# A change to a kernel

A Trainium2 kernel in raw Bass. Each change is traced through the code before it is run; then its result is given, and at the end why.

## The inputs

From the reference program:

~~~python
kernel_name = 'mk_seq_postln_d1_jaxref_r8_7190a7'
_drawn_inputs = setup_inputs
def setup_inputs(seed: int=0):
    np.random.seed(seed)
    _w = jnp.asarray
    def _L0_attn_setup():
        import jax, jax.numpy as jnp
        import numpy as np
        B, T, C, H = (2, 256, 128, 16)
        R = 32
        LORA_SCALE = 0.5
        HD = C // H
        def lora_linear(x, w, b, la, lb):
            return x @ w.T + b + LORA_SCALE * (x @ la.T @ lb.T)
        key = jax.random.key(seed)
        ks = jax.random.split(key, 8)
        std = 0.02
        return {'x': jax.random.normal(ks[0], (B, T, C), jnp.float32), 'w_attn': jax.random.normal(ks[1], (3 * C, C), jnp.float32) * std, 'b_attn': jnp.zeros((3 * C,), jnp.float32), 'la_attn': jax.random.normal(ks[2], (R, C), jnp.float32) * std, 'lb_attn': jax.random.normal(ks[3], (3 * C, R), jnp.float32) * std, 'w_proj': jax.random.normal(ks[4], (C, C), jnp.float32) * std, 'b_proj': jnp.zeros((C,), jnp.float32), 'la_proj': jax.random.normal(ks[5], (R, C), jnp.float32) * std, 'lb_proj': jax.random.normal(ks[6], (C, R), jnp.float32) * std}
    _L0_attn_in = _L0_attn_setup()
    def _L0_ffn_setup():
        import jax, jax.numpy as jnp
        import numpy as np
        NUM_EXPERTS = 8
        TOP_K = 2
        B, T, D, F = (4, 256, 128, 352)
        key = jax.random.key(seed)
        ks = jax.random.split(key, 5)
        return {'x': jax.random.normal(ks[0], (B, T, D), dtype=jnp.float32), 'router_w': jax.random.normal(ks[1], (D, NUM_EXPERTS), dtype=jnp.float32) * 0.02, 'gate_proj': jax.random.normal(ks[2], (NUM_EXPERTS, D, F), dtype=jnp.float32) * 0.02, 'up_proj': jax.random.normal(ks[3], (NUM_EXPERTS, D, F), dtype=jnp.float32) * 0.02, 'down_proj': jax.random.normal(ks[4], (NUM_EXPERTS, F, D), dtype=jnp.float32) * 0.02}
    _L0_ffn_in = _L0_ffn_setup()
    _d = {'L0_attn_x': _L0_attn_in['x'], 'L0_attn_w_attn': _L0_attn_in['w_attn'], 'L0_attn_b_attn': _L0_attn_in['b_attn'], 'L0_attn_la_attn': _L0_attn_in['la_attn'], 'L0_attn_lb_attn': _L0_attn_in['lb_attn'], 'L0_attn_w_proj': _L0_attn_in['w_proj'], 'L0_attn_b_proj': _L0_attn_in['b_proj'], 'L0_attn_la_proj': _L0_attn_in['la_proj'], 'L0_attn_lb_proj': _L0_attn_in['lb_proj'], 'L0_ffn_router_w': _L0_ffn_in['router_w'], 'L0_ffn_gate_proj': _L0_ffn_in['gate_proj'], 'L0_ffn_up_proj': _L0_ffn_in['up_proj'], 'L0_ffn_down_proj': _L0_ffn_in['down_proj']}
    _x0 = _d['L0_attn_x']
    _d['L0_attn_x'] = jax.random.normal(jax.random.fold_in(jax.random.key(seed), 1), (4, 512, 128), dtype=_x0.dtype)
    del _x0
    return _d
def setup_inputs(seed=0):
    import zlib
    import numpy as np
    out = dict(_drawn_inputs(seed))
    spreads = {'L0_attn_b_attn': (0.0, 0.398), 'L0_attn_b_proj': (0.0, 0.1)}
    factors = {'L0_attn_w_attn': 8.0,
     'L0_attn_la_attn': 8.0,
     'L0_attn_lb_attn': 8.0,
     'L0_attn_la_proj': 8.0,
     'L0_attn_lb_proj': 8.0,
     'L0_ffn_router_w': 8.0,
     'L0_ffn_gate_proj': 8.0,
     'L0_ffn_up_proj': 8.0,
     'L0_ffn_down_proj': 8.0}
    for name, (base, spread) in spreads.items():
        noise = np.random.default_rng([zlib.crc32(name.encode()), seed]).standard_normal(out[name].shape)
        drawn = base * np.exp(spread * noise) if base else spread * noise
        out[name] = jnp.asarray(drawn.astype(out[name].dtype))
    for name, factor in factors.items():
        out[name] = (out[name] * factor).astype(out[name].dtype)
    return out
~~~

## The kernel

This version passes the check below. Parts that the changes do not touch are left out, as marked.

~~~python
from contextlib import ExitStack
import math
import concourse.bass as bass
from concourse import mybir
ALU = mybir.AluOpType
ACT = mybir.ActivationFunctionType
F32 = mybir.dt.float32
BF16 = mybir.dt.bfloat16
I32 = mybir.dt.int32
U32 = mybir.dt.uint32
AX_X = mybir.AxisListType.X
P = 128
def causal_attention_then_top2_experts(
    nc: bass.Bass,
    x: bass.AP, w_attn: bass.AP, b_attn: bass.AP, la_attn: bass.AP, lb_attn: bass.AP,
    w_proj: bass.AP, b_proj: bass.AP, la_proj: bass.AP, lb_proj: bass.AP,
    router_w: bass.AP, gate_proj: bass.AP, up_proj: bass.AP, down_proj: bass.AP,
    out: bass.AP, parts_scratch: bass.AP, rows_scratch: bass.AP, chosen_scratch: bass.AP,
):
    B, T, C = x.shape
# ... lines 21 to 24 left out
    SCALE = float(D) ** -0.5
# ... lines 26 to 28 left out
    F = gate_proj.shape[2]
    TOKENS = B * T
# ... lines 31 to 41 left out
    FC = [(c, min(P, F - c)) for c in range(0, F, P)]
    NFC = len(FC)
    REGION = TOKENS + 2 * P
    MAX_TILES = TOKENS // P
    ET = (2 * TOKENS + E * (P - 1)) // P
    def sure_tiles(batches):
        return -(-(2 * batches * T - E * (P - 1)) // P)
    TILES_FROM = (0, sure_tiles(B - 2), sure_tiles(B - 1), ET)
    PHASES = len(TILES_FROM) - 1
    OLD_TILES = (2 * (B - 1) * T + E * (P - 1)) // P
    LISTS = 2 * E
    ROW = C + 2
# ... lines 54 to 60 left out
    with ExitStack() as ctx:
# ... lines 62 to 80 left out
        identf = sb("identf", [P, P])
        identb = sb("identb", [P, P], BF16)
        before = sb("before", [P, P], BF16)
# ... lines 84 to 159 left out
        counts = sb("counts", [P, PHASES, E])
# ... lines 161 to 170 left out
        ends = sb("ends", [P, LISTS])
        tile_no = sb("tile_no", [P, ET, 1])
        past = reuse((ET - TILES_FROM[PHASES - 1]) * LISTS)
        pastn = reuse((ET - TILES_FROM[PHASES - 1]) * LISTS)
        expert_f = sb("expert_f", [P, ET])
        first_f = sb("first_f", [P, ET])
        behind = sb("behind", [P, ET])
        expert_of = sb("expert_of", [P, ET], I32)
        row_of = sb("row_of", [P, ET], I32)
        fill_f = sb("fill_f", [P, E])
        fill_row = sb("fill_row", [P, E], I32)
        region_f = sb("region_f", [P, E])
        fill = sb("fill", [P, 2, ROW])
        GUW = sb("GUW", [P, E, 2, F])
        DW = sb("DW", [P, E, NFC, C])
        up_front = GUW[:, 0:E // 2].rearrange("p e w f -> p (e w f)")
        up_back = GUW[:, E // 2:E].rearrange("p e w f -> p (e w f)")
        down_flat = DW[:, :, :, :].rearrange("p e k c -> p (e k c)")
        early_parts, late_parts = parts_in(early[:, 0:2 * PARTS * T]), parts_in(down_flat[:, 0:2 * PARTS * T])
        parts = [early_parts[:, 0], early_parts[:, 1], late_parts[:, 0], late_parts[:, 1]]
        values = up_front[:, 0:B * T].rearrange("p (b t) -> p b t", b=B)
        qk = up_back[:, 0:4 * T].rearrange("p (b s t) -> p b s t", b=2, s=2)
        taken = [0]
# ... lines 194 to 203 stand in the diff
        xg, ys = old_stacks(Qs, ET, ROW), old_stacks(Ks, ET, C)
        back_halves = [stack[:, QPB * (B - 1):G].rearrange("p g c t -> p (g c t)").bitcast(F32)
                       .rearrange("p (b j t c) -> p b j t c", b=B // 2, j=2, t=TB) for stack in (Qs, Ks)]
        def back(b, j, t0=0, t1=TB):
            return back_halves[b % 2][:, b // 2, j, t0:t1]
        slot = [pb(f"slot{i}", [P, 2 * T]) for i in range(3)]
        pvo = pb("pvo", [P, T])
        misc = pb("misc", [P, T])
        def bank(b):
            return misc[:, :] if b < B - 1 else slot[2][:, T:2 * T]
        lb_loaded, w_loaded, la_loaded, late_loaded, bqk_loaded = sem("lb_loaded"), sem("w_loaded"), sem("la_loaded"), sem("late_loaded"), sem("bqk_loaded")
        x_loaded = [sem(f"x_loaded{b}") for b in range(B)]
        consts_ready, ident_ready, ident0, mask_ready = sem("consts_ready"), sem("ident_ready"), sem("ident0"), sem("mask_ready")
        ones_ready, masks_loaded = sem("ones_ready"), sem("masks_loaded")
        ones_loaded = [sem(f"ones_loaded{b}") for b in range(B)]
        weights_full, weights_out = sem("weights_full"), sem("weights_out")
        xT_full, xT_out = sem("xT_full"), sem("xT_out")
        q_full, k_full, v_full = sem("q_full"), sem("k_full"), sem("v_full")
        qk_out, v_out = sem("qk_out"), sem("v_out")
        split_rest, values_out = sem("split_rest"), sem("values_out")
        late_rest, late_mid = sem("late_rest"), sem("late_mid")
        high_out, mid_out, low_out = ([sem(f"{part}_out{s}") for s in range(2)] for part in ("high", "mid", "low"))
        stacks_loaded = [sem(f"stacks_loaded{b}") for b in range(B)]
# ... lines 227 to 243 left out
        shift1_ready, residual_done, prefix_read = sem("shift1_ready"), sem("residual_done"), sem("prefix_read")
# ... lines 245 to 248 left out
        tables_ready = [sem(f"tables_ready{p}") for p in range(PHASES)]
# ... lines 250 to 252 left out
        xgT_full, xgT_ready = sem("xgT_full"), sem("xgT_ready")
        gate_full, gu_full, silu_done, h_ready = sem("gate_full"), sem("gu_full"), sem("silu_done"), sem("h_ready")
        weights_ready, y_full, ys_ready = sem("weights_ready"), sem("y_full"), sem("ys_ready")
# ... lines 256 to 268 left out
        def s_view(n, i, at):
            return slot[n][:, :].rearrange("p (c k) -> p c k", c=2)[:, :, at:at + (i + 1) * HALF]
        def t_view(u, n):
            kb, _, heads = T_UNITS[u]
            return slot[n][:, :].rearrange("p (a c k) -> p a c k", a=2, k=[512, 512, 256, 128][kb])[:, :, 0:heads // 2, 0:PW[kb]]
# ... lines 274 to 280 left out
        PIECES = ((0, 1, 0, FIRST_CHANNELS), (1, QPB, FIRST_CHANNELS, P))
        KEYS_HIGH = sum(part == 0 for part in K_PARTS)
        def stack_rows(eng, b, s, part):
            for e in range(PRODUCTS):
                if (Q_PARTS, K_PARTS)[s][e] == part:
                    eng.dma_start((Qs, Ks)[s][e:P:BLOCK, QPB * b:QPB * (b + 1)].rearrange("p g c t -> p (g c t)"),
                                  parts[b][:, s, part, :]).then_inc(stacks_loaded[b], 16)
        def first_rows(eng, s, part, piece, loaded):
            g0, g1, n0, n1 = PIECES[piece]
            for e in range(PRODUCTS):
                if (Q_PARTS, K_PARTS)[s][e] == part:
                    eng.dma_start((Qs, Ks)[s][e:P:BLOCK, g0:g1].rearrange("p g c t -> p (g c t)"),
                                  parts[0][n0:n1, s, part, :]).then_inc(loaded, 16)
        def wait_first_group(eng):
            eng.wait_ge(first_loaded, 16 * (2 * PRODUCTS - KEYS_HIGH))
            eng.wait_ge(keys_loaded[0], 16 * KEYS_HIGH)
        def wait_other_groups(eng):
            eng.wait_ge(stacks_loaded[0], 16 * (2 * PRODUCTS - KEYS_HIGH))
            eng.wait_ge(keys_loaded[1], 16 * KEYS_HIGH)
        def free_rows(a):
            return slice(HALF * a + PRODUCTS, HALF * a + PRODUCTS + BLOCK * PARTS, BLOCK)
        def clear_stacks(eng, b):
            for stack in (Qs, Ks):
# ... lines 304 to 311 stand in the diff
        def _(sp):
            sp.dma_start(X[:, 0:TB, :], x_tiles[:, 0:TB, :]).then_inc(x_loaded[0], 16)
            sp.dma_start(LB[:, 0:3, :], lb_attn.rearrange("(j p) r -> p j r", p=P)).then_inc(lb_loaded, 16)
            sp.dma_start(WA[:, :, :], w_attn.rearrange("(j p) c -> p j c", p=P)).then_inc(w_loaded, 16)
            sp.dma_start(LA[:, 0, :], la_attn).then_inc(la_loaded, 16)
            for b in range(1, B):
                sp.dma_start(X[:, b * TB:(b + 1) * TB, :], x_tiles[:, b * TB:(b + 1) * TB, :]).then_inc(x_loaded[b], 16)
                if b == 1:
                    for s in range(2):
                        for _, _, n0, n1 in PIECES:
                            sp.dma_start(bqkf[n0:n1, s:s + 1], b_attn[s * C + n0:s * C + n1].rearrange("(g a d) -> a d g", a=2, d=D),
                                         allow_slow_non_contiguous=True).then_inc(bqkf_loaded, 16)
            def load_parts(b, s):
                sp.wait_ge(cleared[b], 1)
                sp.wait_ge(high_out[s], b + 1)
                stack_rows(sp, b, s, 0)
                sp.wait_ge(*((mid_out[s], b + 1) if b < 2 else (late_mid, 2 * (b - 2) + s + 1)))
                stack_rows(sp, b, s, 1)
                sp.wait_ge(low_out[s], b + 1)
                stack_rows(sp, b, s, 2)
            def store_maxrows(g):
                sp.wait_ge(mT_copied, g + 1)
                for a in range(2):
                    sp.dma_start(Qs[free_rows(a), g].rearrange("e c (i q) -> e (c i) q", q=HALF),
                                 mT[:, g % 2, HALF * a:HALF * (a + 1)]).then_inc(maxrows[g % 2], 16)
            def load_expert(e):
                for w, src in enumerate((gate_proj, up_proj)):
                    sp.dma_start(GUW[:, e, w, :], src[e]).then_inc(experts_loaded, 16)
                full = F // P
                sp.dma_start(DW[:, e, 0:full, :], down_proj[e, 0:full * P, :].rearrange("(k p) c -> p k c", p=P)).then_inc(experts_loaded, 16)
                sp.dma_start(DW[0:F - full * P, e, full, :], down_proj[e, full * P:F, :]).then_inc(experts_loaded, 16)
# ... lines 343 to 371 left out
            def first_row(j):
                return sp.value_load(row_of[0:1, bass.ds(j, 1)], min_val=0, max_val=E * REGION - P)
            def load_rows(j):
                ring = j % RING
                at = first_row(j)
                if j >= RING:
                    sp.wait_ge(xg_loaded[ring], 16 * (j // RING))
                sp.dma_start(xg[:, j, :], rows_scratch[bass.ds(at, P), :]).then_inc(xg_loaded[ring], 16)
            sp.wait_ge(tables_ready[0], 1)
# ... lines 381 to 383 left out
            for j in range(TILES_FROM[1]):
                load_rows(j)
            sp.wait_ge(tables_ready[1], 1)
            sp.wait_ge(scattered[B - 2], 2 * TB * 16)
            for j in range(TILES_FROM[1], TILES_FROM[2] - E // 2):
                load_rows(j)
            sp.wait_ge(fills_ready, 1)
            for e in range(E):
                if e % 2 == 0:
                    load_rows(TILES_FROM[2] - E // 2 + e // 2)
                at = sp.value_load(fill_row[0:1, e:e + 1], min_val=e * REGION, max_val=e * REGION + TOKENS)
                sp.dma_start(rows_scratch[bass.ds(at, 2 * P), :].rearrange("(p a) c -> p (a c)", a=2),
                             fill[:, :, :].rearrange("p a c -> p (a c)")).then_inc(filled, 16)
            sp.wait_ge(tables_ready[2], 1)
            sp.wait_ge(scattered[B - 1], 2 * TB * 16)
            sp.wait_ge(filled, 16 * E)
            for j in range(TILES_FROM[2], ET):
# ... lines 401 to 406 left out
            for r in range(RING):
                sp.wait_ge(y_scattered[r], 16 * len(range(r, ET, RING)))
# ... lines 409 to 419 left out
        def _(pool):
            pool.dma_start(RW[:, :], router_w).then_inc(rw_loaded, 16)
            pool.memset(identf[:, :], 0.0).then_inc(ident0, 1)
# ... lines 423 to 425 left out
            pool.affine_select(out=identf[:, :], in_=identf[:, :], compare_op=ALU.not_equal, fill=1.0,
# ... lines 427 to 437 left out
            pool.tensor_copy(identb[:, :], identf[:, :]).then_inc(consts_ready, 1)
            for h in range(2):
                other = slice(HALF * (1 - h), HALF * (2 - h))
                pool.tensor_copy(swap[:, HALF * h:HALF * (h + 1)], identf[:, other])
# ... lines 442 to 472 left out
            pool.iota(tile_no[:, :, :], pattern=[[1, ET], [0, 1]], base=0, channel_multiplier=0,
# ... lines 474 to 535 left out
            def scatter_rows(b, n):
# ... lines 537 to 541 left out
                pool.indirect_dma_start(rows_scratch, bass.IndirectOffsetOnAxis(place[:, b % 2, j, t:t + 1], 0),
                                        rows[:, b % 2, j, t, :], None).then_inc(scattered[b], 16)
            def gates(b):
# ... lines 545 to 555 left out
                pool.tensor_tensor(second, first, egap[:, :], ALU.mult).then_inc(gates_done, 1)
# ... lines 557 to 643 left out
            pool.wait_ge(exp_done, NU * (G - 1) + 3)
            scatter_rows(B - 2, 1)
            pool.wait_ge(exp_done, NU * (G - 1) + 5)
            scatter_rows(B - 2, 2)
            pool.wait_ge(exp_done, NU * G)
            scatter_rows(B - 2, 3)
            for tile in range(4):
                pool.wait_ge(gate_full, tile + 1)
                scatter_rows(B - 2, 4 + tile)
            def scatter_results(j):
                ring = j % RING
                pool.wait_ge(ys_ready, j + 1)
                if j >= RING:
                    pool.wait_ge(y_scattered[ring], 16 * (j // RING))
                pool.indirect_dma_start(chosen_scratch, bass.IndirectOffsetOnAxis(xg[:, j, C:C + 1].bitcast(U32), 0),
                                        ys[:, j, :], None, bounds_check=2 * TOKENS - 1,
                                        oob_is_err=False).then_inc(y_scattered[ring], 16)
            inverse_deviation(B - 1)
            scatter_results(0)
            number_rows(B - 1)
            for j in range(1, FIRST_RESULTS - 2):
                scatter_results(j)
            gates(B - 1)
            for j in range(FIRST_RESULTS - 2, FIRST_RESULTS):
# ... lines 668 to 674 stand in the diff
                    scatter_rows(B - 1, r)
            scattered_results = FIRST_RESULTS
            for n in range(at + 4, ET + 1):
                pool.wait_ge(ys_ready, n)
                for _ in range(2 if n % 3 == 0 else 1):
                    if scattered_results < n:
                        scatter_results(scattered_results)
                        scattered_results += 1
            for j in range(scattered_results, ET):
                scatter_results(j)
            def last_deviation(n, b, t0, t1):
                pool.wait_ge(stats_ready, B + n + 1)
                pool.tensor_scalar(veps2[:, b, t0:t1], mv2[:, b, t0:t1, 1], EPS, None, ALU.add).then_inc(veps_ready, 1)
                pool.wait_ge(veps_ready, B + n + 1)
                pool.tensor_tensor(rstd2[:, b, t0:t1], veps2[:, b, t0:t1], minus_half[:, t0:t1], ALU.pow).then_inc(rstd_ready, 1)
            for b in range(B - 1):
                last_deviation(b, b, 0, TB)
            last_deviation(B - 1, B - 1, 0, TB // 2)
            last_deviation(B, B - 1, TB // 2, TB)
        @block.scalar
        def _(act):
            act.dma_start(LB[:, 3, :], lb_proj).then_inc(lb_loaded, 16)
            for s in range(2):
# ... lines 698 to 703 left out
            def copy_xT(b):
                act.wait_ge(xT_full, b + 1)
                if b >= 2:
                    act.wait_ge(v_full, b - 1)
                act.activation(xT[:, b % 2, :], misc[:, :], ACT.Copy).then_inc(xT_out, 1)
# ... lines 709 to 713 left out
            def copy_values(b, src):
                act.wait_ge(v_full, b + 1)
                act.activation(values[:, b, :], src, ACT.Copy).then_inc(values_out, 1)
            def clear_second():
                act.wait_ge(ident0, 2)
                for stack in (Qs, Ks):
                    flat = stack[:, QPB:2 * QPB].rearrange("p g c t -> p (g c t)").bitcast(F32)
                    last = act.activation(flat, pick[:, 0:1].broadcast_to([P, QPB * T]), ACT.Copy)
                last.then_inc(cleared[1], 1)
            copy_xT(0)
            clear_second()
            copy_xT(1)
            act.wait_ge(bqk_loaded, 32)
            act.wait_ge(bqkf_loaded, 64)
            copy_high(0, 0, slot[0][:, 0:T])
            copy_high(0, 1, slot[0][:, T:2 * T])
            copy_high(1, 0, slot[2][:, 0:T])
            copy_high(1, 1, slot[2][:, T:2 * T])
            copy_values(0, slot[1][:, T:2 * T])
            copy_values(1, slot[1][:, 0:T])
            act.wait_ge(weights_full, 3)
            act.activation(WPT[:, :], pvo[:, 0:C], ACT.Copy).then_inc(proj_weights, 1)
            copy_xT(2)
            copy_high(2, 0, pvo[:, :])
            copy_high(2, 1, misc[:, :])
            copy_values(2, pvo[:, :])
            copy_xT(3)
            copy_high(3, 0, pvo[:, :])
            def copy_mT(g):
                act.wait_ge(mT_full, g + 1)
                act.activation(mT[:, g % 2, :], misc[0:MAX_ROWS, 0:P], ACT.Copy).then_inc(mT_copied, 1)
            def copy_pv(g):
# ... lines 746 to 748 left out
                act.activation(pvs[:, :], pvo[:, :], ACT.Copy).then_inc(pvs_copied, 1)
            def copy_yT(b):
                act.wait_ge(fT_full, b + 1)
                act.activation(yT[:, :], bank(b), ACT.Copy).then_inc(fT_out, 1)
            def normed(b):
# ... lines 754 to 756 left out
                for t in range(TB):
                    last = act.activation(rows[:, b % 2, 0, t, 0:C], XR[:, t, :], ACT.Identity, bias=shift1[:, t:t + 1], scale=rstd[:, t:t + 1])
                last.then_inc(x1_ready, 1)
            def copy_x1(b):
                act.wait_ge(x1T_full, b + 1)
                act.activation(x1T[:, :], bank(b), ACT.Copy).then_inc(x1T_out, 1)
            def copy_scores(b):
                act.wait_ge(router_full, b + 1)
                act.activation(sc[:, :, :].rearrange("p t e -> p (t e)"), bank(b)[:, 0:TB * E], ACT.Copy).then_inc(scores_copied, 1)
            def copy_mid(n):
                b, s = 2 + n // 2, n % 2
                act.wait_ge(late_rest, n + 1)
                act.activation(parts[b][:, s, 1, :], qk[:, b - 2, s, :], ACT.Copy).then_inc(late_mid, 1)
# ... lines 770 to 772 left out
            def exp(g, u):
# ... lines 774 to 777 left out
                act.activation(p_view(g % 2, kb)[:, h0:h0 + heads, :].rearrange("p (c a) q -> p a c q", a=2), t_view(u, k_slot(g, u)), ACT.Exp,
                               scale=SCALE).then_inc(exp_done, 1)
# ... lines 780 to 791 left out
                if g >= 1:
                    copy_pv(g - 1)
                if g + 1 < G:
                    copy_mT(g + 1)
                exp(g, 2)
                if 1 <= g <= 4:
                    copy_mid(g - 1)
                if k == 2 and b >= 0 and g < G - 2:
                    copy_scores(b)
                exp(g, 3)
                exp(g, 4)
                if g == G - 2:
                    exp_gap(b)
                exp(g, 5)
                if k == 1 and b >= 0:
                    normed(b)
            copy_mT(0)
            copy_high(3, 1, pvo[:, :])
            copy_values(3, misc[:, :])
            act.wait_ge(low_out[0], 2)
            act.wait_ge(low_out[1], 2)
            for g in range(G):
                step(g)
# ... lines 815 to 828 stand in the diff
                if s < ET:
                    silu(s)
                if s == 1:
                    copy_yT(B - 1)
                if s == 4:
# ... lines 834 to 841 stand in the diff
                for t in range(TB if b < B - 1 else TB // 2):
                    tile = X[:, b * TB + t, :]
                    last = act.activation(tile, tile, ACT.Identity, bias=shift2[:, b, t:t + 1], scale=rstd2[:, b, t:t + 1])
                last.then_inc(norm2, 1)
            act.wait_ge(rows_done, 1)
            for j in range(2):
                act.dma_start(back(B - 1, j, TB // 2, TB), chosen[j, B - 1, :, TB // 2:TB]).then_inc(late_back, 16)
            for b in range(B):
                normed2(b)
            half = slice(B * TB - TB // 2, B * TB)
            act.wait_ge(last_half, 1)
            act.dma_start(out_tiles[:, half, :], X[:, half, :]).then_inc(out_stored, 16)
        @block.vector
        def _(dve):
            chain = [0]
            def link(instruction):
                instruction.then_inc(dchain, 1)
                chain[0] += 1
                dve.wait_ge(dchain, chain[0])
            dve.memset(pvo[:, :], 0.0)
            clear_stacks(dve, 0)
            dve.memset(V9[:, :, :, :, D:D + 1], 1.0)
            dve.wait_ge(weights_full, 1)
            dve.tensor_scalar(lbT[:, :, :].rearrange("r j p -> r (j p)"), slot[1][0:LORA_R, 0:T], LORA_SCALE, None,
                              ALU.mult).then_inc(weights_out, 1)
            dve.wait_ge(weights_full, 2)
            for j in range(2):
                for _, _, n0, n1 in PIECES:
                    last = dve.tensor_copy(WTf[:, j, n0:n1].rearrange("p (a d g) -> p a d g", a=2, d=D),
                                           slot[2][:, j * C + n0:j * C + n1].rearrange("p (g a d) -> p a d g", a=2, d=D))
            last.then_inc(first_weights, 1)
            for j in range(2):
                dve.tensor_copy(WT[:, j, :].rearrange("p (a d g) -> p a d g", a=2, d=D),
                                slot[2][:, j * C:(j + 1) * C].rearrange("p (g a d) -> p a d g", a=2, d=D))
            dve.tensor_copy(WT[:, 2, :], slot[2][:, 2 * C:3 * C]).then_inc(weights_out, 1)
            def split(b, s, out):
                high, mid, low = (parts[b][:, s, e, :] for e in range(PARTS))
                dve.wait_ge(high_out[s], b + 1)
                dve.scalar_tensor_tensor(out=out, in0=slot[2 * b][:, s * T:(s + 1) * T], scalar=(bqk if b else bqkf)[:, s:s + 1], in1=high,
# ... lines 881 to 892 left out
            def row_max(g, u):
# ... lines 894 to 896 left out
                for i, at in S_UNITS[u]:
                    last = dve.tensor_reduce(negm[:, g % 2, :, i], s_view(q_slot(g, u), i, at), AX_X, ALU.max, negate=True)
                last.then_inc(max_done, 1)
            def normalize(g):
# ... lines 901 to 905 left out
                dve.tensor_tensor(Y[:, :, i * HQ * D:(i + 1) * HQ * D].rearrange("p t (h d) -> p t h d", h=HQ), v[:, :, :, 0:D],
                                  rl[:, :, :].rearrange("p t (h a) -> p t h a", a=1).broadcast_to([P, TB, HQ, D]),
                                  ALU.mult).then_inc(y_done, 1)
# ... lines 909 to 923 left out
            def shift_mean(b):
                dve.wait_ge(rstd_ready, b + 1)
                dve.scalar_tensor_tensor(out=shift1[:, :], in0=mv[:, :, 0], scalar=-1.0, in1=rstd[:, :],
                                         op0=ALU.mult, op1=ALU.mult).then_inc(shift1_ready, 1)
# ... lines 928 to 948 left out
            def rank_rows(b):
# ... lines 950 to 952 left out
                for j in range(2):
                    last = dve.tensor_tensor(ranks[:, j], hot[:, j], bank(b)[:, 0:TB * E].rearrange("p (t e) -> p t e", e=E), ALU.mult)
                last.then_inc(prefix_read, 1)
            def place_rows(b):
                dve.wait_ge(prefix_read, b + 1)
# ... lines 958 to 961 left out
                dve.scalar_tensor_tensor(out=place[:, b % 2], in0=topf[:, :, :], scalar=float(REGION), in1=rank[:, :, :],
                                         op0=ALU.mult, op1=ALU.add).then_inc(place_ready, 1)
# ... lines 964 to 968 left out
            def list_of(p):
                lists = E if p < PHASES - 1 else LISTS
                n = TILES_FROM[p + 1] - TILES_FROM[p]
# ... lines 972 to 974 left out
            def list_lengths(p):
                lists = list_of(p)[0]
                dve.wait_ge(counted, p + 1)
                link(whole_tiles(finish[:, lists - E:lists], p, P - 1 if p < PHASES - 1 else 0))
                dve.tensor_tensor(to_next[:, 0:lists], finish[:, 0:lists], starts[:, 1:lists + 1], ALU.subtract)
                link(dve.tensor_tensor(left[:, 0:lists], finish[:, 0:lists], starts[:, 0:lists], ALU.subtract))
            def list_ends(p):
                lists = list_of(p)[0]
                link(dve.tensor_tensor(products[:, 0:lists, 0:lists], lower[:, 0:lists, 0:lists],
                                       left[:, 0:lists].rearrange("p (a l) -> p a l", a=1).broadcast_to([P, lists, lists]), ALU.mult))
                link(dve.tensor_reduce(ends[:, 0:lists], products[:, 0:lists, 0:lists], AX_X, ALU.add))
            def lists_passed(p):
# ... lines 987 to 990 left out
                link(dve.tensor_tensor(pastn_p, past_p, over_tiles(to_next[:, 0:lists]), ALU.mult))
# ... lines 992 to 995 left out
            def tiles_firsts(p):
# ... lines 997 to 999 left out
                if lists == LISTS:
                    link(dve.tensor_scalar(behind_p, first_p, -1.0, finish[:, LISTS - 1:LISTS], ALU.mult, ALU.add))
                    link(dve.tensor_tensor(behind_p, behind_p, past_p[:, :, LISTS - 1], ALU.mult))
                    link(dve.tensor_tensor(first_p, first_p, behind_p, ALU.add))
            def tiles_rows(p):
                lists, n, past_p, _, expert_p, first_p, _ = list_of(p)
                first = TILES_FROM[p]
                if lists == LISTS:
                    link(dve.scalar_tensor_tensor(out=expert_p, in0=past_p[:, :, E - 1], scalar=-float(E), in1=expert_p,
                                                  op0=ALU.mult, op1=ALU.add))
                    link(dve.tensor_scalar(expert_p, expert_p, float(E - 1), None, ALU.min))
                link(dve.tensor_scalar(first_p, first_p, float(P), None, ALU.mult))
                dve.tensor_copy(expert_of[:, first:first + n], expert_p)
                dve.scalar_tensor_tensor(out=row_of[:, first:first + n], in0=expert_p, scalar=float(REGION), in1=first_p,
                                         op0=ALU.mult, op1=ALU.add).then_inc(tables_ready[p], 1)
            def lists_stopped(p):
                n = list_of(p)[1]
                link(dve.tensor_tensor(started[:, :], ends[:, 0:E], left[:, 0:E], ALU.subtract))
                link(dve.tensor_scalar(started[:, :], started[:, :], -1.0, float(n), ALU.mult, ALU.add))
# ... lines 1019 to 1027 left out
            def old_tiles():
                link(whole_tiles(finish[:, 0:E], PHASES - 2, 0))
                link(dve.tensor_copy(starts[:, E:LISTS], finish[:, 0:E]))
            def fills():
                link(dve.tensor_tensor(fill_f[:, :], counts[:, PHASES - 1], region_f[:, :], ALU.add))
# ... lines 1033 to 1054 left out
                    if u == 1 and k == 3 and b >= 0 and scores:
                        rank_rows(b)
                    if u == 3 and 1 <= g <= 4:
                        late_lows(g - 1)
            for g in range(2):
                for u in range(NU):
                    row_max(g, u)
            step(0)
            wait_first_group(dve)
            wait_other_groups(dve)
            dve.wait_ge(stacks_loaded[1], 16 * STACK_DMAS)
            for g in range(1, 4):
                step(g)
            dve.wait_ge(lists_ready, 1)
            for g in range(4, G - 2):
                step(g)
            tables(0)
            step(G - 2)
            lists_stopped(0)
            rank_rows(B - 2)
            place_rows(B - 2)
            tables(1)
            step(G - 1)
            lists_stopped(1)
# ... lines 1079 to 1107 stand in the diff
                    choose_two(B - 1)
                if s == 8:
                    fills()
                if s == 9:
                    list_lengths(PHASES - 1)
                if s == 10:
                    list_ends(PHASES - 1)
                if s == 11:
                    lists_passed(PHASES - 1)
                if s == 12:
                    tiles_lists(PHASES - 1)
                if s == 13:
                    tiles_firsts(PHASES - 1)
                if s == 14:
# ... lines 1122 to 1127 stand in the diff
                if s == 3:
                    shift_mean(B - 1)
                if s == 6:
                    mark_chosen(B - 1)
                if s == 7:
                    rank_rows(B - 1)
                    place_rows(B - 1)
            def add_results(b, t0, t1):
                for j in range(2):
                    tiles = X[:, b * TB + t0:b * TB + t1, :]
                    link(dve.tensor_tensor(tiles, tiles, back(b, j, t0, t1), ALU.add))
            def add_old(b):
                dve.wait_ge(back_loaded[b], 32)
                add_results(b, 0, TB)
                statistics(X[:, b * TB:(b + 1) * TB, :], mv2[:, b])
            def add_last(semaphore, t0, t1):
                b = B - 1
                dve.wait_ge(semaphore, 32)
                add_results(b, t0, t1)
                statistics(X[:, b * TB:(b + 1) * TB, :], mv2[:, b], t0, t1)
            def shift(b, t1=TB):
                dve.wait_ge(rstd_ready, B + b + 1)
                dve.scalar_tensor_tensor(out=shift2[:, b, 0:t1], in0=mv2[:, b, 0:t1, 0], scalar=-1.0, in1=rstd2[:, b, 0:t1],
# ... lines 1151 to 1156 stand in the diff
                if b:
                    shift(b - 1)
            add_last(back_loaded[B - 1], 0, TB // 2)
            shift(B - 2)
            add_last(late_back, TB // 2, TB)
            shift(B - 1, TB // 2)
            dve.wait_ge(rstd_ready, 2 * B + 1)
            for t in range(TB // 2, TB):
                tile = X[:, (B - 1) * TB + t, :]
                last = dve.tensor_scalar(tile, tile, mv2[:, B - 1, t, 0:1], rstd2[:, B - 1, t:t + 1], ALU.subtract, ALU.mult)
            last.then_inc(last_half, 1)
        @block.tensor
        def _(pe):
            def transpose_x(b):
                pe.wait_ge(x_loaded[b], 16)
                if b:
                    pe.wait_ge(xT_out, b)
                for t in range(TB):
                    last = pe.transpose(misc[:, t * P:(t + 1) * P], X[:, b * TB + t, :], identf[:, :])
                last.then_inc(xT_full, 1)
            pe.wait_ge(ident_ready, 1)
            transpose_x(0)
            pe.wait_ge(lb_loaded, 32)
            for j in range(4):
                last = pe.transpose(slot[1][0:LORA_R, j * P:(j + 1) * P], LB[:, j, :], identf[:, :])
            last.then_inc(weights_full, 1)
            pe.wait_ge(w_loaded, 16)
            for j in range(3):
                pe.matmul(slot[2][:, j * C:(j + 1) * C], WA[:, j, :], identf[:, :], start=(j == 0), stop=False, skip_group_check=True)
            pe.wait_ge(la_loaded, 16)
            pe.wait_ge(weights_out, 1)
            pe.matmul(slot[2][:, 0:3 * C], LA[:, 0, :], lbT[:, 0:3, :].rearrange("r j p -> r (j p)"), start=False, stop=True,
# ... lines 1189 to 1198 left out
            project_qk(0, 0, slot[0][:, 0:T])
            project_qk(0, 1, slot[0][:, T:2 * T])
            pe.wait_ge(weights_out, 2)
            pe.wait_ge(xT_out, 2)
            project_qk(1, 0, slot[2][:, 0:T])
            project_qk(1, 1, slot[2][:, T:2 * T])
            project_values(0, slot[1][:, T:2 * T])
            project_values(1, slot[1][:, 0:T])
            transpose_x(2)
            pe.wait_ge(late_loaded, 16 * LATE_DMAS)
            pe.matmul(pvo[:, 0:C], WP[:, :], identf[:, :], start=True, stop=False, skip_group_check=True)
            pe.matmul(pvo[:, 0:C], LA[:, 1, :], lbT[:, 3, :], start=False, stop=True, skip_group_check=True).then_inc(weights_full, 1)
# ... lines 1211 to 1216 left out
            def scores_q(g, u):
                for n, (i, at) in enumerate(S_UNITS[u]):
                    v = s_view(q_slot(g, u), i, at)
# ... lines 1220 to 1222 left out
                for i, at in S_UNITS[u]:
                    v = s_view(q_slot(g, u), i, at)
# ... lines 1225 to 1246 left out
            def transpose_max(g):
                pe.wait_ge(mparts_ready, g + 1)
                first, second = (mparts[:, g % 2, MAX_ROWS * c:MAX_ROWS * (c + 1)] for c in range(2))
                pe.matmul(misc[0:MAX_ROWS, 0:P], first, identb[:, :], start=True, stop=False, skip_group_check=True)
                pe.matmul(misc[0:MAX_ROWS, 0:P], second, swap[:, :], start=False, stop=True, skip_group_check=True).then_inc(mT_full, 1)
            def weighted_values(g, kb):
# ... lines 1253 to 1258 left out
                for h in range(HQ):
                    last = pe.matmul(pvo[32 * h:32 * h + D + 1, kb * P:T], V9[:, g, kb, h, :], p_view(g % 2, kb)[:, h, :],
# ... lines 1261 to 1263 left out
            def transpose_pv(g):
                pe.wait_ge(pvs_copied, g + 1)
                for t in range(TB):
                    last = pe.transpose(bank(g // QPB if g == G - 1 else 0)[:, t * P:(t + 1) * P], pvs[:, t * P:(t + 1) * P], identf[:, :])
                last.then_inc(yT_full, 1)
            def transpose_y(b):
                pe.wait_ge(y_done, QPB * b + QPB)
                for t in range(TB):
                    last = pe.transpose(bank(b)[:, t * P:(t + 1) * P], Y[:, t, :], identf[:, :])
# ... lines 1273 to 1278 left out
            def transpose_x1(b):
                pe.wait_ge(x1_ready, b + 1)
                for t in range(TB):
                    last = pe.transpose(bank(b)[:, t * P:(t + 1) * P], rows[:, b % 2, 0, t, 0:C], identf[:, :])
# ... lines 1283 to 1302 left out
            def step(g):
# ... lines 1304 to 1346 left out
                if k == 3 and ended:
                    pe.wait_ge(prefix_read, b + 1)
# ... lines 1349 to 1402 left out
            def last_step(g, b):
# ... lines 1404 to 1415 left out
                pe.wait_ge(prefix_read, b + 1)
# ... lines 1417 to 1428 left out
            project_qk(2, 0, pvo[:, :])
            project_qk(2, 1, misc[:, :])
            wait_first_group(pe)
            pe.wait_ge(ones_loaded[0], 32)
            for g in range(2):
                for u in range(NU):
# ... lines 1435 to 1446 left out
                    if n == 1:
                        pe.wait_ge(qk_out, 1)
                        project_values(2, pvo[:, :])
                        pe.wait_ge(qk_out, 2)
                        transpose_x(3)
                    if n == NU:
                        pe.wait_ge(values_out, 3)
                        pe.wait_ge(xT_out, 4)
                        project_qk(3, 0, pvo[:, :])
                    if n == NU + 2:
                        transpose_max(0)
                    if n == NU + 3:
                        pe.wait_ge(qk_out, 3)
                        project_qk(3, 1, pvo[:, :])
                    if n == NU + 5:
                        pe.wait_ge(mT_copied, 1)
                        project_values(3, misc[:, :])
            for g in range(G - 2):
                if g % 4 == 0:
                    pe.wait_ge(v_out, g // 4 + 1)
                if g % 4 == 2:
                    pe.wait_ge(stacks_loaded[(g + 2) // 4], 16 * STACK_DMAS)
                    pe.wait_ge(ones_loaded[(g + 2) // 4], 32)
                if g == 0:
                    pe.wait_ge(qk_out, 4)
                    pe.wait_ge(values_out, B)
                if g == 4:
                    pe.wait_ge(lists_ready, 1)
                step(g)
            next_to_last_step(G - 2, B - 2)
            last_step(G - 1, B - 2)
# ... lines 1478 to 1515 stand in the diff
                    transpose_pv(G - 1)
                if s == 2:
                    project(B - 1)
                if s == 5:
                    transpose_x1(B - 1)
# ... lines 1521 to 1532 stand in the diff
                    route(B - 1)
            pe.wait_ge(experts_loaded, 16 * 4 * E)
            weighted_values(G - 1, 1)
            pe.wait_ge(tables_ready[0], 1)
            pe.wait_ge(y_done, G - 1)
            transpose_rows(0)
            weighted_values(G - 1, 2)
            weighted_values(G - 1, 3)
            expert_steps(expert_step)
_INS = ['L0_attn_x', 'L0_attn_w_attn', 'L0_attn_b_attn', 'L0_attn_la_attn', 'L0_attn_lb_attn', 'L0_attn_w_proj',
        'L0_attn_b_proj', 'L0_attn_la_proj', 'L0_attn_lb_proj', 'L0_ffn_router_w', 'L0_ffn_gate_proj',
        'L0_ffn_up_proj', 'L0_ffn_down_proj']
_OUTS = [((4, 512, 128), 'float32')]
def kernel(**inputs):
    import numpy as _np
    import concourse.bacc as _bacc
    from concourse import mybir as _mybir
    from concourse.bass_utils import run_bass_kernel_spmd as _run
    nc = _bacc.Bacc("TRN2", target_bir_lowering=False, num_devices=1)
    arrays, args = {}, []
    for name in _INS:
        a = _np.ascontiguousarray(inputs[name])
        arrays[f"in_{name}_dram"] = a
# ... lines 1556 to 1565 left out
~~~

## The check

Each version is built for the chip and then run in the instruction-level simulator with its race detector on. The run must end, and the outputs must be finite and agree with the reference within bounds. A version can fail by a data race, a semaphore race, a deadlock, NaN or inf, wrong values, a read of memory that it has not written, or a refusal by the build. The simulator fills memory that was never written with NaN and refuses most reads of bytes that still belong to an earlier tile.

## Change 1, to the kernel above

~~~diff
--- before.py
+++ after.py
@@ -194,10 +194,11 @@
         def take(n):
             taken[0] += n
             return free_p[:, taken[0] - n:taken[0]]
-        xgT = take(2 * P).rearrange("p (n t) -> p n t", n=2)
-        GU_now = take(2 * 2 * F).rearrange("p (n w f) -> p n w f", n=2, w=2)
-        sg = take(2 * NFC * P).rearrange("p (n f) -> p n f", n=2)
-        hid = take(2 * NFC * P).rearrange("p (n f) -> p n f", n=2)
+        DEEP = 3
+        xgT = take(DEEP * P).rearrange("p (n t) -> p n t", n=DEEP)
+        GU_now = take(DEEP * 2 * F).rearrange("p (n w f) -> p n w f", n=DEEP, w=2)
+        sg = take(DEEP * NFC * P).rearrange("p (n f) -> p n f", n=DEEP)
+        hid = take(DEEP * NFC * P).rearrange("p (n f) -> p n f", n=DEEP)
         def old_stacks(stack, n, width):
             flat = stack[:, 0:QPB * (B - 1)].rearrange("p g c t -> p (g c t)").bitcast(F32)
             return flat[:, 0:n * width].rearrange("p (n c) -> p n c", n=n)
@@ -304,8 +305,18 @@
                 last = eng.memset(stack[:, QPB * b:QPB * (b + 1)].rearrange("p g c t -> p (g c t)").bitcast(I32), 0)
             last.then_inc(cleared[b], 1)
         FIRST_RESULTS = 6
+        THREE_SLOTS = 10
+        def tile_slot(s):
+            return s % 2 if s < THREE_SLOTS else (s - THREE_SLOTS + 2) % 3
+        def slot_before(s):
+            return max((r for r in range(s) if tile_slot(r) == tile_slot(s)), default=-1)
+        def rows_in_step(s):
+            late = TILES_FROM[PHASES - 1]
+            if s + 2 == late:
+                return ()
+            return tuple(j for j in ((late, s + 2) if s + 1 == late else (s + 2,)) if j < ET)
         def expert_steps(step):
-            for s in range(ET + 1):
+            for s in range(ET + 2):
                 step(s)
         block = ctx.enter_context(nc.Block())
         @block.sync
@@ -668,7 +679,7 @@
                 scatter_results(j)
             scatter_rows(B - 1, 0)
             scatter_rows(B - 1, 1)
-            at = FIRST_RESULTS + 2
+            at = FIRST_RESULTS + 1
             for n, rows_ in ((0, (2,)), (1, (3, 4)), (2, (5,)), (3, (6, 7))):
                 pool.wait_ge(ys_ready, at + n)
                 for r in rows_:
@@ -815,14 +826,13 @@
             act.activation(shift2[:, 0, 0:1], bqk[:, 0:1], ACT.Silu)
             copy_pv(G - 1)
             def silu(s):
-                two = s % 2
                 act.wait_ge(gate_full, s + 1)
-                if s >= 2:
-                    act.wait_ge(h_ready, s - 1)
-                act.activation(sg[:, two, :], slot[two][:, 0:NFC * P], ACT.Silu).then_inc(silu_done, 1)
+                if s >= DEEP:
+                    act.wait_ge(h_ready, s - DEEP + 1)
+                act.activation(sg[:, s % DEEP, :], slot[tile_slot(s)][:, 0:NFC * P], ACT.Silu).then_inc(silu_done, 1)
             def weigh(j):
                 act.wait_ge(y_full, j + 1)
-                act.activation(ys[:, j, :], pvo[:, 0:C], ACT.Copy, scale=xg[:, j, C + 1:C + 2]).then_inc(ys_ready, 1)
+                act.activation(ys[:, j, :], pvo[:, j % 2 * C:(j % 2 + 1) * C], ACT.Copy, scale=xg[:, j, C + 1:C + 2]).then_inc(ys_ready, 1)
             def expert_step(s):
                 if s == 6:
                     copy_scores(B - 1)
@@ -834,8 +844,8 @@
                     normed(B - 1)
                 if s == 5:
                     copy_x1(B - 1)
-                if s >= 1:
-                    weigh(s - 1)
+                if s >= 2:
+                    weigh(s - 2)
             expert_steps(expert_step)
             def normed2(b):
                 act.wait_ge(shift_ready, b + 1)
@@ -1079,29 +1089,27 @@
             old_tiles()
             def copy_xT(j):
                 dve.wait_ge(xgT_full, j + 1)
-                if j >= 2:
-                    dve.wait_ge(gu_full, j - 1)
-                dve.tensor_copy(xgT[:, j % 2, :], misc[:, 0:P]).then_inc(xgT_ready, 1)
+                if j >= DEEP:
+                    dve.wait_ge(gu_full, j - DEEP + 1)
+                dve.tensor_copy(xgT[:, j % DEEP, :], misc[:, j % 2 * P:(j % 2 + 1) * P]).then_inc(xgT_ready, 1)
             def copy_weights(j):
                 if j == 0:
                     dve.wait_ge(experts_loaded, 16 * 4 * E)
                 if j in TILES_FROM:
                     dve.wait_ge(tables_ready[TILES_FROM.index(j)], 1)
                 e = dve.value_load(expert_of[0:1, bass.ds(j, 1)], min_val=0, max_val=E - 1)
-                if j >= 2:
-                    dve.wait_ge(gu_full, j - 1)
-                dve.tensor_copy(GU_now[:, j % 2], GUW[:, bass.ds(e, 1), :, :].rearrange("p e w f -> p (e w) f")).then_inc(weights_ready, 1)
+                if j >= DEEP:
+                    dve.wait_ge(gu_full, j - DEEP + 1)
+                dve.tensor_copy(GU_now[:, j % DEEP], GUW[:, bass.ds(e, 1), :, :].rearrange("p e w f -> p (e w) f")).then_inc(weights_ready, 1)
             def hidden(s):
-                two = s % 2
                 dve.wait_ge(silu_done, s + 1)
                 dve.wait_ge(gu_full, s + 1)
-                if s >= 2:
-                    dve.wait_ge(y_full, s - 1)
-                dve.tensor_tensor(hid[:, two, :], slot[two][:, T:T + NFC * P], sg[:, two, :], ALU.mult).then_inc(h_ready, 1)
+                if s >= DEEP:
+                    dve.wait_ge(y_full, s - DEEP + 1)
+                dve.tensor_tensor(hid[:, s % DEEP, :], slot[tile_slot(s)][:, T:T + NFC * P], sg[:, s % DEEP, :], ALU.mult).then_inc(h_ready, 1)
             def expert_step(s):
-                if s + 1 < ET:
-                    copy_xT(s + 1)
-                    copy_weights(s + 1)
+                for j in rows_in_step(s):
+                    copy_weights(j)
                 if s == 0:
                     normalize(G - 1)
                 if s == 6:
@@ -1122,6 +1130,8 @@
                     tiles_rows(PHASES - 1)
                 if s < ET:
                     hidden(s)
+                for j in rows_in_step(s):
+                    copy_xT(j)
                 if s == 2:
                     residual(B - 1)
                     deviations(B - 1)
@@ -1151,6 +1161,8 @@
                                          op0=ALU.mult, op1=ALU.mult).then_inc(shift_ready, 1)
             copy_weights(0)
             copy_xT(0)
+            copy_weights(1)
+            copy_xT(1)
             expert_steps(expert_step)
             for b in range(B - 1):
                 add_old(b)
@@ -1478,38 +1490,36 @@
             def transpose_rows(j):
                 ring = j % RING
                 pe.wait_ge(xg_loaded[ring], 16 * (j // RING + 1))
-                if j >= 1:
-                    pe.wait_ge(xgT_ready, j)
-                pe.transpose(misc[:, 0:P], xg[:, j, 0:C], identf[:, :]).then_inc(xgT_full, 1)
+                if j >= 2:
+                    pe.wait_ge(xgT_ready, j - 1)
+                pe.transpose(misc[:, j % 2 * P:(j % 2 + 1) * P], xg[:, j, 0:C], identf[:, :]).then_inc(xgT_full, 1)
             def gate_up(s):
-                two = s % 2
+                n, three = tile_slot(s), s % DEEP
                 pe.wait_ge(xgT_ready, s + 1)
-                if s >= 2:
-                    pe.wait_ge(h_ready, s - 1)
+                if s == THREE_SLOTS:
+                    pe.wait_ge(prefix_read, B)
+                if slot_before(s) >= 0:
+                    pe.wait_ge(h_ready, slot_before(s) + 1)
                 pe.wait_ge(weights_ready, s + 1)
                 for w, full in enumerate((gate_full, gu_full)):
                     for k, (f0, fn) in enumerate(FC):
-                        last = pe.matmul(slot[two][0:fn, w * T + k * P:w * T + (k + 1) * P], GU_now[:, two, w, f0:f0 + fn], xgT[:, two, :],
+                        last = pe.matmul(slot[n][0:fn, w * T + k * P:w * T + (k + 1) * P], GU_now[:, three, w, f0:f0 + fn], xgT[:, three, :],
                                          start=True, stop=True)
                     last.then_inc(full, 1)
             def down(j, e):
                 pe.wait_ge(h_ready, j + 1)
-                if j >= 1:
-                    pe.wait_ge(ys_ready, j)
+                if j >= 2:
+                    pe.wait_ge(ys_ready, j - 1)
                 for k, (f0, fn) in enumerate(FC):
-                    last = pe.matmul(pvo[:, 0:C], hid[0:fn, j % 2, k * P:(k + 1) * P], DW[0:fn, bass.ds(e, 1), k, :].rearrange("p e c -> p (e c)"),
+                    last = pe.matmul(pvo[:, j % 2 * C:(j % 2 + 1) * C], hid[0:fn, j % DEEP, k * P:(k + 1) * P], DW[0:fn, bass.ds(e, 1), k, :].rearrange("p e c -> p (e c)"),
                                      start=(k == 0), stop=(k == NFC - 1))
                 last.then_inc(y_full, 1)
             def expert_number(j):
                 return pe.value_load(expert_of[0:1, bass.ds(j, 1)], min_val=0, max_val=E - 1)
             experts = {}
             def expert_step(s):
-                if s + 1 == TILES_FROM[1]:
-                    pe.wait_ge(tables_ready[1], 1)
                 if s == 0:
-                    experts[0] = expert_number(0)
-                if s + 1 < ET:
-                    transpose_rows(s + 1)
+                    transpose_rows(1)
                 if s < ET:
                     gate_up(s)
                 if s == 0:
@@ -1521,12 +1531,14 @@
                 if s == 7:
                     pe.wait_ge(scores_copied, B)
                     count_before(B - 1)
-                if s + 1 < ET:
-                    if s + 1 == TILES_FROM[2]:
-                        pe.wait_ge(tables_ready[2], 1)
-                    experts[s + 1] = expert_number(s + 1)
-                if s >= 1:
-                    down(s - 1, experts[s - 1])
+                for j in rows_in_step(s):
+                    transpose_rows(j)
+                if 1 <= s <= ET:
+                    if s - 1 in TILES_FROM:
+                        pe.wait_ge(tables_ready[TILES_FROM.index(s - 1)], 1)
+                    experts[s - 1] = expert_number(s - 1)
+                if s >= 2:
+                    down(s - 2, experts[s - 2])
                 if s == 1:
                     transpose_y(B - 1)
                 if s == 5:
~~~

### Trace

1. The hunks, in order.
- H1: `xgT`, `GU_now`, `sg`, `hid` go from 2 to `DEEP = 3` slots, taken from `free_p`.
- H2: adds `tile_slot`, `slot_before`, `rows_in_step`; `expert_steps` runs to `ET + 2`.
- H3: pool `at` goes from 8 to 7; waits on `ys_ready`.
- H4: `silu` reads `slot[tile_slot(s)]` and writes `sg[s % 3]`; `weigh` reads `pvo[:, j % 2 * C:...]`.
- H5: `weigh(s - 2)` in place of `weigh(s - 1)`.
- H6: DVE `copy_xT` reads `misc[:, j % 2 * P:...]`; rings of 3; `copy_weights` follows `rows_in_step`.
- H7: `copy_xT` moves after `hidden(s)`.
- H8: prologue adds `copy_weights(1)`, `copy_xT(1)`.
- H9: PE `transpose_rows` writes a half of `misc` and waits `xgT_ready >= j - 1`; `gate_up` uses `tile_slot`; `down` writes a half of `pvo` and waits `ys_ready >= j - 1`.
- H10: transposes move after `gate_up`; `expert_number(s - 1)`, `down(s - 2)`.

2. Numbers. B = 4, T = 512, C = 128, F = 352, E = 8, NFC = 3, TOKENS = 2048. ET = (4096 + 1016) // 128 = 39. sure_tiles(2) = ceil(1032 / 128) = 9, sure_tiles(3) = ceil(2056 / 128) = 17. TILES_FROM = (0, 9, 17, 39), late = 17. `rows_in_step(s)`: s = 0 gives (2,), s = 14 gives (16,), s = 15 gives (), s = 16 gives (17, 18), s = 36 gives (38,), s = 37 gives (). With the prologue, tiles 0 to 38 each appear once and in order, so the counts on `xgT_full`, `xgT_ready` and `weights_ready` stay j + 1.

3. H1 space. The old take is 256 + 1408 + 768 + 768 = 3200 elements; the new one is 384 + 2112 + 1152 + 1152 = 4800. The size of `free_p` stands in lines that are left out, so the fit cannot be decided here.

4. PSUM geometry. `pvo = pb("pvo", [P, T])` and `misc = pb("misc", [P, T])` hold 512 fp32 columns each, 2 KiB a partition, one bank each. The two halves of 128 columns, bytes 0-511 and 512-1023, lie in one bank and cover all four quadrants. The Trainium skill, "PSUM — Partial Sum Buffer", states that a different address in the same bank and quadrant still collides, that a TensorE write against a ScalarE or VectorE read raises `PSUM_COLLISION`, and that the guard must go by bank and quadrant, not by address.

5. `pvo`: is `down(j)` ordered against `weigh(j - 1)`? The old code waited `ys_ready >= j`, the completion of `weigh(j - 1)`. The new line is `pe.wait_ge(ys_ready, j - 1)`, which covers `weigh(j - 2)` only.
- j = 0 (step 2): writes columns 0-127, `y_full` = 1. ACT `weigh(0)` reads columns 0-127 after `y_full >= 1`.
- j = 1 (step 3): writes columns 128-255, with no `ys_ready` wait, since `j >= 2` is false. Its other wait is `h_ready >= 2`.
- Is there an indirect order? PE step 3 runs `gate_up(3)` (waits `xgT_ready >= 4`, `h_ready >= 2`, `weights_ready >= 4`), `transpose_rows(5)` (waits `xgT_ready >= 4`), then `down(1)`. `xgT_ready >= 4` is `copy_xT(3)`, DVE step 1, after `hidden(1)`, which waited `silu_done >= 2`. On ACT the order is silu(0), silu(1), silu(2), weigh(0), silu(3). Of these, PE thus knows only up to silu(1), which precedes `weigh(0)`.
- `weigh(0)` and `down(1)` are therefore unordered on the bank of `pvo`.
- Middle trip, step 20, `down(18)`: `gate_up(20)` has tile_slot(20) = 12 % 3 = 0 and slot_before = 17, so `h_ready >= 18`. `transpose_rows(22)` waits `xgT_ready >= 21`, `copy_xT(20)` in DVE step 18 after `hidden(18)`, hence silu(18). `weigh(17)` is in ACT step 19, after silu(19). Again unordered.
- Last trip, step 40: `down(38)` waits `h_ready >= 39` and `ys_ready >= 37`. `hidden(38)` follows silu(38) in ACT step 38; `weigh(37)` is in step 39. Nothing joins them.
A ScalarE read and a TensorE write of one bank go without a semaphore on nearly every tile.

6. `misc`: `transpose_rows(j)` against `copy_xT(j - 1)`. The wait is now `xgT_ready >= j - 1`, the copy of tile j - 2. In step 0, `transpose_rows(1)` has no such wait and writes columns 128-255 while DVE `copy_xT(0)` reads columns 0-127 after `xgT_full >= 1`. Between `transpose_rows(0)` and `transpose_rows(1)` stand `weighted_values(G - 1, 2)` and `(G - 1, 3)`, whose waits are left out; no printed line ties them to `xgT_ready`. In step s, `gate_up(s)` waits `xgT_ready >= s + 1` and `transpose_rows(s + 2)` waits the same value, the copy of tile s. `copy_xT(s + 1)` sits in DVE step s - 1 after `hidden(s - 1)`, and PE has seen at most `h_ready >= s - 1` by slot reuse. For s = 0, `transpose_rows(2)` runs with `xgT_ready >= 1` while `copy_xT(1)` may be reading the bank. This second bank conflict, TensorE write against VectorE read, comes earlier in program order than the one of step 5.

7. Same-byte reuse. `transpose_rows(j)` overwrites the half of tile j - 2 after `xgT_ready >= j - 1`; `down(j)` overwrites the half of j - 2 after `ys_ready >= j - 1`. Both are closed by address. `start=(k == 0)` of `down(j)` clears bits, not data, and the group of j - 1 has ended in PE order, so the sums are right.

8. SBUF rings. `copy_xT(j)` and `copy_weights(j)` wait `gu_full >= j - 2`, the end of `gate_up(j - 3)`, the earlier reader of slot j % 3. `silu(s)` waits `h_ready >= s - 2` for `hidden(s - 3)`; `hidden(s)` waits `y_full >= s - 2` for `down(s - 3)`. Each ring has its guard.

9. `slot[2]`. tile_slot(10) = 2, tile_slot(11) = 0, tile_slot(12) = 1; slot_before gives -1, 8, 9. `bank(B - 1)` is `slot[2][:, T:2 * T]`, last read by `rank_rows(3)` in DVE step 7, and `pe.wait_ge(prefix_read, B)` at s = 10 covers it. `copy_scores` and `copy_x1` on ACT precede silu(7), known to PE through `xgT_ready >= 11`.

10. Deadlock. `copy_weights(9)` in DVE step 7 waits `tables_ready[1]`, made earlier on DVE. `tiles_rows(2)` is in DVE step 14, before `copy_weights(17)` in step 16. `transpose_rows(17)` in PE step 16 needs `scattered[3]` complete, which needs `ys_ready >= 10`, `weigh(9)` in step 11. Pool reaches `gates(B - 1)` after `scatter_results(3)`, needing `ys_ready >= 4`, ACT step 5, which depends on PE step 5. `hidden(s)` needs `down(s - 3)` from PE step s - 1. `down(s - 2)` needs `weigh(s - 4)` from step s - 2. No cycle appears in the printed lines. `expert_number(s - 1)` is guarded by `tables_ready` at s = 1, 10, 18.

11. Weighing. The address-level guards and counts hold. The fault left is the splitting of the single banks `misc` and `pvo` into halves, with the waits relaxed by one tile, so that PE writes a bank while DVE or ACT reads it. The missing order is structural and holds on every schedule; it is met first at `transpose_rows(1)` or `(2)` against `copy_xT`, then at `down(1)` against `weigh(0)`. The undecided size of `free_p` ranks below it. The forecast is a data race by PSUM bank conflict.

Verdict before the run: it fails with a data race (chance of passing: 22 in 100).

### Result

The version failed with a data race.

~~~text
PsumBankConflict: PSUM bank conflict (core 0): DVE READ(misc) and the earlier PE WRITE(misc) both use PSUM bank 7, partitions 0-31, and nothing orders them: the earlier instruction is PE instruction #1797 and engine DVE is only synchronized with PE instructions through #1788.
Prior Instruction I-6289 :  PE Matmult wait:S[xg_loaded1]>=16 out=[dt.float32@misc_set+128:[[512, 128], [1, 128]]] in=[dt.float32@identf_set:[[128, 128], [1, 128]], dt.float32@Qs_set+130:[[8192, 128], [1, 128]]] start_tensor_calc=True stop_tensor_calc=True is_transpose=True tile_size=(128, 128) tile_position=(0, 0)  update:S[xgT_full]++1
Current Instruction I-2958 : DVE TensorCopy wait:S[xgT_full]>=1 out=[dt.float32@Pt_set:[[10240, 128], [1, 128]]] in=[dt.float32@misc_set:[[512, 128], [1, 128]]]  update:S[xgT_ready]++1
~~~

## Trying a fix

Step 6 found this fault: PE #1797, `transpose_rows(1)`, writes `misc` from column 128 while `copy_xT(0)` reads column 0; both use bank 7, and DVE knows PE only through #1788. The waits must cover tile j - 1; `pvo` in `down` has the same slip.

~~~diff
--- before.py
+++ after.py
@@ -1491,6 +1491,6 @@
                 ring = j % RING
                 pe.wait_ge(xg_loaded[ring], 16 * (j // RING + 1))
-                if j >= 2:
-                    pe.wait_ge(xgT_ready, j - 1)
+                if j >= 1:
+                    pe.wait_ge(xgT_ready, j)
                 pe.transpose(misc[:, j % 2 * P:(j % 2 + 1) * P], xg[:, j, 0:C], identf[:, :]).then_inc(xgT_full, 1)
             def gate_up(s):
@@ -1509,6 +1509,6 @@
             def down(j, e):
                 pe.wait_ge(h_ready, j + 1)
-                if j >= 2:
-                    pe.wait_ge(ys_ready, j - 1)
+                if j >= 1:
+                    pe.wait_ge(ys_ready, j)
                 for k, (f0, fn) in enumerate(FC):
                     last = pe.matmul(pvo[:, j % 2 * C:(j % 2 + 1) * C], hid[0:fn, j % DEEP, k * P:(k + 1) * P], DW[0:fn, bass.ds(e, 1), k, :].rearrange("p e c -> p (e c)"),
~~~

Each PE write of `misc` or `pvo` now follows the read of tile j - 1. The new risk is a deadlock. `transpose_rows(s + 2)` needs a copy from DVE step s - 1; `transpose_rows(18)` needs `copy_xT(17)`, which needs `gate_up(16)`, issued earlier. `down(s - 2)` needs `weigh(s - 3)` from ACT step s - 1. No cycle appears. The three-slot rings remain; left-out lines on `free_p` and earlier readers could still hide a fault. Chance of passing: 82 in 100.

The patched version passed the check.

The run confirms that the patched version passes the whole check, race detector and deadlock included; it was not run on a chip. The patch cures the fault. It gives up the overlap of a PE write with the previous tile's read. The `pvo` wait was not tested alone. "a copy from DVE step s - 1" fails at s = 0, where `copy_xT(1)` is in the prologue, and at s = 16, where `transpose_rows(18)` needs `copy_xT(17)` from DVE step 16.

## Why change 1 failed

The rule is in the Trainium skill, "PSUM — Partial Sum Buffer": two engines must be kept apart per bank and quadrant, whatever the addresses. The original kernel was protected by `if j >= 1: pe.wait_ge(xgT_ready, j)`, and for `pvo` by `if j >= 1: pe.wait_ge(ys_ready, j)`. On a chip, an overlap in time raises `PSUM_COLLISION` and can corrupt the read (not run).

The trace in hindsight. Step 6, resting on step 4, decided it and named the reported pair. One general statement in step 6 is false: "`copy_xT(s + 1)` sits in DVE step s - 1". For s = 16, `copy_xT(17)` is in step 16, since `rows_in_step(15)` is empty; for s = 0 it is in the prologue. Step 6 left open the left-out waits of `weighted_values`; the message shows that they do not order the pair. The doubt of step 3 is settled: the kernel built with 4800 elements taken. The `pvo` conflict of step 5 was never reported, since the failing run stopped at `misc` and the patched version mends both. Step 10's finding of no deadlock is borne out by the patched version, which completed with the same steps and two stricter waits.

To carry over. When a PSUM buffer is split into alternating halves and the producer's wait is relaxed by one tile, check that the halves lie in different 2 KiB banks or different 32-partition quadrants, or that another wait orders the write after the other engine's read, and trace the first trips, where the relaxed wait is skipped altogether.
